# A change to a kernel

A Trainium2 kernel in raw Bass. Each change is traced through the code before it is run; then its result is given, and at the end why.

## The inputs

From the reference program:

~~~python
kernel_name = 'mk_audio_tower_d2_tok_audfeat512_r4_db443b'
~~~

The reference program's inputs, by name, type and shape:

~~~text
x: float32 [8, 4096, 128]
L0_tok_W: float32 [1, 128]
L0_tok_b: float32 [1]
L0_attn_ln_w: float32 [128]
L0_attn_Wc: float32 [128, 64]
L0_attn_Wqkv: float32 [64, 384]
L0_attn_Wreso: float32 [64, 16]
L0_attn_qn_w: float32 [32]
L0_attn_kn_w: float32 [32]
L0_attn_Wg: float32 [64, 128]
L0_attn_head_decay: float32 [4]
L0_attn_temperature: float32 [1]
L0_attn_Wp: float32 [128, 128]
L0_attn_mem_w: float32 [128]
L0_ffn_Wr: float32 [128, 8]
L0_ffn_br: float32 [8]
L0_ffn_W1: float32 [8, 128, 512]
L0_ffn_b1: float32 [8, 512]
L0_ffn_W2: float32 [8, 512, 128]
L0_ffn_b2: float32 [8, 128]
L1_attn_video_embeds: float32 [128, 64, 128]
L1_attn_Wq: float32 [128, 128]
L1_attn_bq: float32 [128]
L1_attn_Wk: float32 [128, 128]
L1_attn_bk: float32 [128]
L1_attn_Wv: float32 [128, 128]
L1_attn_bv: float32 [128]
L1_attn_Wo: float32 [128, 128]
L1_attn_bo: float32 [128]
L1_ffn_router_w: float32 [128, 8]
L1_ffn_w1: float32 [8, 128, 512]
L1_ffn_b1: float32 [8, 512]
L1_ffn_w2: float32 [8, 512, 128]
L1_ffn_b2: float32 [8, 128]
L1_ffn_gamma: float32 [8, 128]
L1_ffn_beta: float32 [8, 128]
~~~

## The kernel

This version passes the check below. Parts that the changes do not touch are left out, as marked.

~~~python
from contextlib import ExitStack
import numpy as np
import concourse.bass as bass
from concourse import mybir
F32 = mybir.dt.float32
F32R = mybir.dt.float32r
BF16 = mybir.dt.bfloat16
I32 = mybir.dt.int32
U32 = mybir.dt.uint32
ALU = mybir.AluOpType
ACT = mybir.ActivationFunctionType
X = mybir.AxisListType.X
ds = bass.ds
# ... lines 14 to 18 left out
G = N // P
# ... lines 20 to 23 left out
E, F = 8, 512
FC = F // P
VID, FR, H1, DH1 = 128, 64, 2, 64
KEYS = VID * FR
KC = 512
VC = KC // FR
NKC = KEYS // KC
SUB = KC // P
# ... lines 32 to 36 left out
def shape_constants():
# ... lines 38 to 67 left out
    return at, np.concatenate(list(cols.values()), 1).astype(np.float32)
# ... lines 69 to 89 left out
class Kept:
    def __init__(self, nc, ctx, has):
# ... lines 92 to 96 left out
        self.keys = sb("keys", [P, H1 * KEYS], F32R)
        self.values = sb("values", [P, H1, KEYS // P, DH1])
        self.wq2 = sb("wq2", [P, H1, P])
        self.wo2 = sb("wo2", [P, 2, D])
        self.bq2 = sb("bq2", [P, H1])
# ... lines 102 to 123 left out
class LayerNorm:
# ... lines 125 to 131 left out
    def statistics(self, dve, hidden):
        with dve.Fori(0, B) as b:
            for i in range(TB):
                dve.bn_stats(self.stats[:, ds(b * TB + i, 1), :].rearrange("p a d -> p (a d)"),
                             hidden[:, ds(b * TB + i, 1), :].rearrange("p a d -> p (a d)")).then_inc(self.steps, 1)
# ... lines 137 to 144 left out
    def batch(self, dve, b, s, hidden, used, ready):
        dve.wait_ge(used, b + 1)
        for i in range(TB):
            g = ds(b * TB + i, 1)
# ... lines 149 to 151 left out
def select_and_project(nc, a, K):
    with ExitStack() as ctx:
# ... lines 154 to 167 left out
        wk2 = sb("wk2", [P, H1, P])
        wvT = sb("wvT", [P, D])
        bk2 = sb("bk2", [P, H1])
        bv_all = sb("bv_all", [P, D])
        emb = sb("emb", [P, 4, SUB, D])
        embT = sb("embT", [P, 2, KC])
        psT = ps("psT", [P, 2, KC])
        psK = ps("psK", [P, H1, KC])
# ... lines 176 to 185 left out
        weights_landed = 16 * (7 + 4 * H1 + 2)
# ... lines 187 to 190 left out
        with nc.Block() as block:
            @block.sync
            def _(sp):
# ... lines 194 to 196 left out
                def load(c, s):
                    sp.dma_start(xbuf[:, s, :, :, :].rearrange("p f t d -> p f (t d)"),
                                 x_chunks[:, :, ds(c * CT * D, CT * D)]).then_inc(x_in[s], 16)
# ... lines 200 to 226 left out
            def _(dve):
                steps = Steps(dve, select_steps)
                dve.nop().then_inc(chunks_reduced, 2)
                dve.nop().then_inc(key_lows, H1)
# ... lines 231 to 234 left out
                with dve.Fori(0, TURNS) as it:
                    steps.turn(it, 2)
                    for s in range(4):
# ... lines 238 to 245 left out
                        dve.tensor_reduce(scores[:, :, ds(c * CT, CT)], prod[:, s % 2], X, ALU.add).then_inc(chunks_reduced, 1)
                        if s % 2 == 0:
                            dve.wait_ge(chunks_reduced, c + 3)
                        for h in range(H1):
                            dve.wait_ge(key_highs, c * H1 + h + 1)
                            cols = ds(c * KC + h * KEYS, KC)
# ... lines 252 to 254 left out
                        dve.tensor_tensor(K.values[:, :, ds(c * SUB, SUB), :].rearrange("p h t e -> p t h e"),
                                          psV[:, s % 2, :].rearrange("p (t h e) -> p t h e", t=SUB, h=H1),
                                          bv_all[:].rearrange("p (h e) -> p h e", h=H1)[:, None].to_broadcast([P, SUB, H1, DH1]),
# ... lines 258 to 270 left out
            def _(act):
# ... lines 272 to 277 left out
                for h in range(H1):
# ... lines 279 to 283 left out
                def load(c, s):
                    act.dma_start(emb[:, s], emb_rows[:, ds(c * SUB, SUB), :]).then_inc(emb_in[s], 16)
# ... lines 286 to 288 left out
                for h in range(H1):
                    for part in range(2):
                        half = slice(part * DH1, (part + 1) * DH1)
                        head = slice(h * DH1, (h + 1) * DH1)
                        act.activation(K.wq2[:, h, half], psT[:, 0, 0:D][:, head], ACT.Copy).then_inc(weightT_copied, 1)
                        act.activation(wk2[:, h, half], psT[:, 0, D:2 * D][:, head], ACT.Copy).then_inc(weightT_copied, 1)
                act.activation(wvT[:], psT[:, 0, 2 * D:3 * D], ACT.Copy).then_inc(weightT_copied, 1)
                for side in range(2):
                    act.activation(K.wo2[:, side, :], psT[:, side, 3 * D:4 * D], ACT.Copy).then_inc(weightT_copied, 1)
                def chunk(c, s, ahead):
                    act.wait_ge(embT_ready, c + 1)
                    act.activation(embT[:, s % 2, :], psT[:, s % 2, :], ACT.Copy).then_inc(embT_copied, 1)
                    if ahead:
                        load(c + 4, s)
                    for h in range(H1):
                        act.wait_ge(keys_ready, c * H1 + h + 1)
                        act.activation(K.keys[:, ds(c * KC + h * KEYS, KC)], psK[:, h, :], ACT.Identity,
# ... lines 306 to 312 left out
            def _(pe):
# ... lines 314 to 318 left out
                pe.wait_ge(weightT_copied, 4 * H1 + 3)
                with pe.Fori(0, TURNS) as it:
                    for s in range(4):
                        c = it * 4 + s
                        pe.wait_ge(emb_in[s], (it + 1) * 16)
                        for t in range(SUB):
# ... lines 325 to 327 left out
                        pe.wait_ge(key_lows, (c + 1) * H1)
                        for h in range(H1):
                            pe.matmul(psK[:, h, :], wk2[:, h, :], embT[:, s % 2, :], start=True, stop=True).then_inc(keys_ready, 1)
                        pe.wait_ge(values_done, c + 1)
                        for t in range(SUB):
# ... lines 333 to 341 left out
def retention(nc, a, K):
    with ExitStack() as ctx:
# ... lines 344 to 358 left out
        with ExitStack() as inner:
# ... lines 360 to 380 left out
            with nc.Block() as block:
                @block.sync
                def _(sp):
# ... lines 384 to 396 left out
                    sp.wait_ge(zeroed, 16 * sum(SLOT_TILES.values()) // E)
# ... lines 398 to 443 left out
                def _(act):
# ... lines 445 to 448 left out
                    def turned(b):
                        act.wait_ge(xnT_ready, b + 1)
                        act.activation(xnT[:], psT[:], ACT.Copy).then_inc(xnT_copied, 1)
# ... lines 452 to 454 left out
                    def keep(b, i):
                        g = b * TB + i
                        act.wait_ge(qkv_ready, g + 1)
                        row = qkv[:, ds(g, 1), :].rearrange("p a d -> p (a d)")
                        act.activation(row[:, 0:2 * D], psQ[:, i % 2, 0:2 * D], ACT.Copy)
                        act.activation(row[:, 2 * D:].rearrange("p (h e) -> p h e", h=H0)[:, :, 0:DH0],
                                       psQ[:, i % 2, 2 * D:3 * D].rearrange("p (h e) -> p h e", h=H0), ACT.Copy)
                        act.activation(params[:, ds(g, 1)].rearrange("p a h c -> p (a h c)"), psQ[:, i % 2, 3 * D:QKV], ACT.Copy).then_inc(qkv_copied, 1)
                    def batch(b, s, more=True):
# ... lines 464 to 472 left out
                        act.activation(gate_out[:, ds(b * TB, TB), :], psG[:, s], ACT.Silu).then_inc(gate_done, 1)
# ... lines 474 to 530 left out
        with ExitStack() as inner:
# ... lines 532 to 535 left out
            feature_steps, squared, exped, scaled, turned, lowered = (sem(n) for n in (
                "feature_steps", "squared", "exped", "qk_scaled", "rotated", "lowered"))
            qk_square_ready, qk_root_ready, features_ready = sem("qk_square_ready"), sem("qk_root_ready"), sem("features_ready")
            def queries_keys(b):
                return qkv[:, ds(b * TB, TB), 0:2 * D]
            with nc.Block() as block:
                @block.scalar
                def _(act):
                    def step(n, s, begins=True, ends=True):
# ... lines 545 to 548 left out
                        if ends:
                            act.wait_ge(lowered, n)
                            act.activation(t1[:, 1 - s], t1[:, 1 - s], ACT.Exp).then_inc(exped, 1)
# ... lines 552 to 576 left out
                def _(dve):
# ... lines 578 to 580 left out
                    def step(n, s, begins=True, ends=True):
# ... lines 582 to 601 left out
                        if ends:
                            dve.wait_ge(exped, n)
# ... lines 604 to 609 left out
                            tiles = ds((n - 1) * TB, TB)
                            values = qkv[:, tiles, 2 * D:].rearrange("p i (h e) -> p i h e", h=H0)[:, :, :, 0:DH0]
                            dve.tensor_tensor(values, values, gate[:, tiles, :][:, :, :, None].to_broadcast([P, TB, H0, DH0]),
# ... lines 613 to 621 left out
        with ExitStack() as inner:
# ... lines 623 to 650 left out
            with nc.Block() as block:
# ... lines 652 to 660 left out
                def _(act):
# ... lines 662 to 664 left out
                    def stage_tile(g, n, m):
                        act.wait_ge(qkT_ready, g + 1)
                        act.activation(stage[:, n % 2, :], qkv[:, ds(g, 1), 0:2 * D].rearrange("p a d -> p (a d)"), ACT.Copy).then_inc(staged, 1)
                    def spread(g, n, m):
                        act.wait_ge(qkT_ready, g + 3)
                        act.wait_ge(acc_ready, g + 1)
                        act.activation(qkT[:, n % 2, :], psQK[:, n % 2, 0:2 * P], ACT.Copy)
                        for h in range(H0):
                            r = slice(h * DH0, (h + 1) * DH0)
                            ins = act.activation(qdiag[r, n % 2, h, :], psQK[r, n % 2, 0:P], ACT.Copy)
                        ins.then_inc(qdiag_set, 1)
                    def copy_o(g, n, m):
                        act.wait_ge(oT_ready, g + 3)
                        act.wait_ge(y_ready, g + 1)
                        act.activation(oT[:, n % 2, :], psO[:, 0:P], ACT.Copy).then_inc(oT_copied, 1)
                    turns(act, (stage_tile, 0), (spread, 1), (copy_o, 4))
                @block.vector
                def _(dve):
# ... lines 683 to 713 left out
                    def finish(g, n, m):
# ... lines 715 to 717 left out
                        dve.scalar_tensor_tensor(y[:, n % 2, :], psY[:, 0:D], oroot[:, n % 2:n % 2 + 1], gate_out[:, ds(g, 1), :].rearrange("p a d -> p (a d)"),
                                                 ALU.mult, ALU.mult).then_inc(y_read, 1)
                        dve.wait_ge(y_read, g + 2)
                        row = K.hidden[:, ds(g, 1), :].rearrange("p a d -> p (a d)")
# ... lines 722 to 724 left out
                def _(pe):
# ... lines 726 to 729 left out
                    def values_of(g):
                        return qkv[:, ds(g, 1), 2 * D:].rearrange("p a d -> p (a d)")
# ... lines 732 to 766 left out
def route_and_mix(nc, a, K, top, out=None):
# ... lines 768 to 774 left out
    with ExitStack() as ctx:
# ... lines 776 to 788 left out
        with ExitStack() as inner:
# ... lines 790 to 795 left out
            logits = sbr("logits", [P, G, E])
# ... lines 797 to 815 left out
            with nc.Block() as block:
# ... lines 817 to 831 left out
                def _(act):
                    act.nop().then_inc(rows_kept, 2)
                    with act.Fori(0, B // 2) as it:
                        for s in range(2):
# ... lines 836 to 838 left out
                            act.activation(normT[:, s, :], psT[:, s, :], ACT.Copy).then_inc(normT_copied, 1)
                            act.activation(normed[:, ds(b * TB, TB), 0:D], norm.rows[:, s], ACT.Copy).then_inc(rows_kept, 1)
# ... lines 841 to 855 left out
                def _(pe):
# ... lines 857 to 864 left out
                    def rate(b, s):
                        pe.wait_ge(normT_copied, b + 1)
                        for i in range(TB):
                            mm = pe.matmul(psR[:, ds(b * (TB * E) + i * E, E)], normT[:, s, i * P:(i + 1) * P], router[:], start=True, stop=True,
# ... lines 869 to 887 left out
                def _(dve):
# ... lines 889 to 899 left out
                    steps.then(dve.tensor_tensor(logits[:], psR[:, 0:G * E].rearrange("p (g e) -> p g e", e=E),
# ... lines 901 to 903 left out
                    scores = logits
                    for k in range(top):
# ... lines 906 to 910 left out
                        if k < top - 1:
                            steps.then(dve.scalar_tensor_tensor(work[:], picked[k][:], -BIG, logits[:], ALU.mult, ALU.add))
# ... lines 913 to 915 left out
                    steps.mark(dve.tensor_copy(before[:], K.const("before")))
# ... lines 917 to 957 left out
        with ExitStack() as inner:
# ... lines 959 to 978 left out
            def slot_rows(ap, t):
                return ap[ds(t * P, PAIR * P), :].rearrange("(n p) d -> p n d", p=P)
            def expert(engine, t):
                return engine.value_load(owner[0:1, ds(t, 1)], min_val=0, max_val=E - 1)
            def experts(engine, first, n):
                return [expert(engine, first + k) for k in range(n)]
            with nc.Block() as block:
# ... lines 986 to 1025 left out
                def _(pe):
                    def first_product(t, s, e):
                        pe.matmul(psH[:, s % 2, :], rowsT[:, s % 2, :], w1[:].rearrange("p e f -> p (e f)")[:, ds(e * F, F)],
# ... lines 1029 to 1037 left out
                    def second_product(t, s, e, bank_used):
# ... lines 1039 to 1041 left out
                        for c in range(FC):
                            mm = pe.matmul(psY[:, s % 2, 0:D], hidT[:, s % 2, c * P:(c + 1) * P],
                                           w2[:].rearrange("p e c d -> p (e c d)")[:, ds(e * (FC * D) + c * D, D)],
# ... lines 1045 to 1072 left out
                def _(act):
                    def rows_copy(t, s):
                        act.wait_ge(rowsT_ready, t + 1)
                        act.activation(rowsT[:, s % 2, :], psX[:, 0:P], ACT.Copy).then_inc(rowsT_copied, 1)
                    def activate(t, s, e):
                        act.wait_ge(hidT_ready, t + 1)
                        flat = b1[:].rearrange("p c e -> p (c e)")
                        for c in range(FC):
                            ins = act.activation(hidT[:, s % 2, c * P:(c + 1) * P], psF[:, s % 2, c * P:(c + 1) * P], ACT.Relu,
                                                 bias=flat[:, ds(e + c * E, 1)])
# ... lines 1083 to 1099 left out
                def _(dve):
# ... lines 1101 to 1104 left out
                    def of_expert(table, e):
                        return table[:].rearrange("p e d -> p (e d)")[:, ds(e * D, D)]
# ... lines 1107 to 1181 left out
def cross_attention(nc, a, K):
    with ExitStack() as ctx:
# ... lines 1184 to 1189 left out
        with ExitStack() as inner:
# ... lines 1191 to 1194 left out
            with nc.Block() as block:
# ... lines 1196 to 1211 left out
                            pe.wait_ge(norm_ready, b + 1)
                            pe.wait_ge(normT_copied, b + 1)
                            for i in range(TB):
                                mm = pe.transpose(psT[:, s, i * P:(i + 1) * P], norm.rows[:, s, i, :], ident)
                            mm.then_inc(normT_ready, 1)
                @block.scalar
                def _(act):
                    act.nop().then_inc(normT_copied, 2)
                    with act.Fori(0, B // 2) as it:
                        for s in range(2):
                            b = it * 2 + s
                            act.wait_ge(normT_ready, b + 1)
                            act.activation(qT[:, ds(b * L, L)], psT[:, s, :], ACT.Copy).then_inc(normT_copied, 1)
        with ExitStack() as inner:
            sba, psa, _ = allocators(nc, inner, "attend")
            q_high = [sba(f"q_high{h}", [P, L], F32R) for h in range(H1)]
            q_low = [sba(f"q_low{h}", [P, L], F32R) for h in range(H1)]
            maxima = sba("maxima", [P, TB, VC], F32R)
            WR = 2 * TB
            weights = sba("weights", [P, WR, KC])
            sums, scales = sba("sums", [P, WR, VC]), sba("scales", [P, WR, VC])
            highT, lowT = sba("highT", [P, 2, 2, KC], F32R), sba("lowT", [P, 2, 2, KC], F32R)
            chunk_values = sba("chunk_values", [P, 2, SUB, 2, DH1], F32R)
            zero = sba("zero", [1, L])
            psL, psT = psa("psL", [P, TB, KC]), psa("psT", [P, 2, KC])
            psA = psa("psA", [P, L])
            psQ = psa("psQ", [P, L])
            zero_set, q_ready, q_highs, q_lows = sem("zero_set"), sem("q_ready"), sem("q_highs"), sem("q_lows")
            logits_ready, maxima_ready, shifted, exped = sem("logits_ready"), sem("maxima_ready"), sem("shifted"), sem("exped")
            summed, scales_ready, normalised = sem("summed"), sem("scales_ready"), sem("normalised")
            left_turned, right_turned, highs, right_reduced, left_lows, right_lows = (sem(n) for n in (
                "left_turned", "right_turned", "highs", "right_reduced", "left_lows", "right_lows"))
            value_highs, value_lows, pairs_mixed = sem("value_highs"), sem("value_lows"), sem("pairs_mixed")
            run_ready, run_copied = sem("run_ready"), sem("run_copied")
            LEFT, RIGHT = 0, 1
            AHEAD = 6
            def runs(engine, run):
                with engine.Fori(0, B) as b:
                    for h in range(H1):
                        run(b, h)
            def unit(b, h, c):
                return ((b * H1 + h) * NKC + c) * TB
            def pair(b, h, c):
                return ((b * H1 + h) * NKC + c) * 2
            def chunks(engine, b, h, chunk):
                chunk(0, 0)
                with engine.Fori(0, (NKC - 4) // 2) as i:
                    chunk(i * 2 + 1, 1)
                    chunk(i * 2 + 2, 0)
                for c in range(NKC - 3, NKC):
                    chunk(c, c % 2)
            def videos(ap):
                return ap.rearrange("p (v f) -> p v f", f=FR)
            with nc.Block() as block:
                @block.tensor
                def _(pe):
                    def project(h, cols):
                        pe.matmul(psQ[:], K.wq2[:, h, :], qT[:, cols], start=True, stop=True).then_inc(q_ready, 1)
                    def logits(h, s, key):
                        tile = slice(s * P, (s + 1) * P)
                        pe.matmul(psL[:, s, :], q_high[h][:, tile], K.keys[:, ds(key, KC)], start=True, stop=False, skip_group_check=True)
                        pe.matmul(psL[:, s, :], q_low[h][:, tile], K.keys[:, ds(key, KC)], start=False, stop=False,
                                  skip_group_check=True).then_inc(logits_ready, 1)
                    def shift(s):
                        pe.matmul(videos(psL[:, s, :]), K.neg_ident[:], maxima[:, s, :, None].to_broadcast([P, VC, FR]),
                                  start=False, stop=True, skip_group_check=True).then_inc(shifted, 1)
                    def turn_weights(w, side):
                        for t in range(2):
                            for k in (2 * side, 2 * side + 1):
                                at = (k % 2) * 2 * P + t * P
                                mm = pe.matmul(psT[:, side, at:at + P], weights[:, w + t, k * P:(k + 1) * P], ident, is_transpose=True,
                                               start=(at == 0), stop=False, skip_group_check=True)
                        return mm
                    def mix(j, half, parity, side):
                        for k in (2 * side, 2 * side + 1):
                            at = slice((k % 2) * 2 * P, (k % 2 + 1) * 2 * P)
                            value = chunk_values[:, parity, k].rearrange("p a e -> p (a e)")
                            for part in (highT, lowT):
                                mm = pe.matmul(psA[:, j * 2 * P:(j + 1) * 2 * P], value, part[:, half, side, at],
                                               start=False, stop=(k == SUB - 1), skip_group_check=True)
                        return mm
                    def pair_step(u, n, j, parity, head, key, begins, earlier):
                        w, newest = 4 * parity + 2 * j, (2 * j + AHEAD) % TB
                        pe.wait_ge(normalised, u + 2)
                        pe.wait_ge(left_lows, n + 1)
                        turn_weights(w, LEFT).then_inc(left_turned, 1)
                        pe.wait_ge(right_lows, n + 1)
                        turn_weights(w, RIGHT).then_inc(right_turned, 1)
                        pe.wait_ge(maxima_ready, u + AHEAD)
                        shift((newest + 3) % TB)
                        pe.wait_ge(exped, u + AHEAD - 3)
                        logits(head, newest, key)
                        if begins:
                            begins()
                        if earlier:
                            mix(*earlier, LEFT)
                            mix(*earlier, RIGHT).then_inc(pairs_mixed, 1)
                        pe.wait_ge(highs, 2 * n + 2)
                        pe.matmul(psT[:, RIGHT, :], K.neg_ident[:], highT[:, j, RIGHT, :], start=False, stop=True,
                                  skip_group_check=True).then_inc(right_reduced, 1)
                        pe.wait_ge(maxima_ready, u + AHEAD + 1)
                        shift(newest)
                        pe.wait_ge(exped, u + AHEAD - 2)
                        logits(head, newest + 1, key)
                    pe.nop().then_inc(pairs_mixed, 4)
                    pe.wait_ge(zero_set, 1)
                    project(0, slice(0, L))
                    pe.wait_ge(q_highs, 1)
                    pe.wait_ge(q_lows, 1)
                    for u in range(AHEAD):
                        if u >= 1:
                            pe.wait_ge(maxima_ready, u)
                            shift((u - 1) % TB)
                        if u >= TB:
                            pe.wait_ge(exped, u - 3)
                        logits(0, u % TB, u // TB * KC)
                    def run(b, h):
                        def begin():
                            project(1 - h, ds((b + h) * L, L))
                            pe.wait_ge(run_copied, b * H1 + h + 1)
                            pe.matmul(psA[:], zero[0:1, 0:P], zero[:], start=True, stop=False, skip_group_check=True)
                        def chunk(c, parity):
                            u, n = unit(b, h, c), pair(b, h, c)
                            at_end = isinstance(c, int)
                            first = at_end and c == 0
                            def target(ahead):
                                if at_end and c + ahead >= NKC:
                                    return 1 - h, (1 - h) * KEYS + (c + ahead - NKC) * KC
                                return h, h * KEYS + (c + ahead) * KC
                            pair_step(u, n, 0, parity, *target(1), begin if first else None, None if first else (1, 1, 1 - parity))
                            pe.wait_ge(value_lows, (b * H1 + h) * NKC + c + 1)
                            if at_end and c == NKC - 2:
                                pe.wait_ge(q_highs, b * H1 + h + 2)
                                pe.wait_ge(q_lows, b * H1 + h + 2)
                            pair_step(u + 2, n + 1, 1, parity, *target(2), None, (0, 0, parity))
                        chunks(pe, b, h, chunk)
                        pe.wait_ge(left_lows, pair(b, h, NKC) + 1)
                        pe.wait_ge(right_lows, pair(b, h, NKC) + 1)
                        mix(1, 1, 1, LEFT)
                        mm = mix(1, 1, 1, RIGHT)
                        mm.then_inc(pairs_mixed, 1)
                        pe.wait_ge(pairs_mixed, pair(b, h, NKC) + 4)
                        pe.nop().then_inc(run_ready, 1)
                    runs(pe, run)
                @block.vector
                def _(dve):
                    dve.memset(zero[:], 0.0).then_inc(zero_set, 1)
                    def low(h, n):
                        dve.wait_ge(q_highs, n)
                        dve.scalar_tensor_tensor(q_low[h][:], psQ[:], K.bq2[:, h:h + 1], q_high[h][:].bitcast(F32),
                                                 ALU.add, ALU.subtract).then_inc(q_lows, 1)
                    def maximum(s, u):
                        dve.wait_ge(logits_ready, u + 1)
                        dve.tensor_reduce(maxima[:, s, :], videos(psL[:, s, :]), X, ALU.max).then_inc(maxima_ready, 1)
                    def total(w, u):
                        dve.wait_ge(exped, u + 1)
                        dve.tensor_reduce(sums[:, w, :], videos(weights[:, w, :]), X, ALU.add).then_inc(summed, 1)
                    def reciprocal(w, u):
                        dve.wait_ge(summed, u + 1)
                        dve.reciprocal(scales[:, w, :], sums[:, w, :]).then_inc(scales_ready, 1)
                    def left_low(n, half):
                        dve.wait_ge(highs, 2 * n + 1)
                        dve.tensor_tensor(lowT[:, half, LEFT, :], psT[:, LEFT, :], highT[:, half, LEFT, :].bitcast(F32),
                                          ALU.subtract).then_inc(left_lows, 1)
                    def step(u, w, between=None):
# ... lines 1377 to 1391 stand in the diff
                            for j in range(2):
                                step(u + 2 * j, 4 * parity + 2 * j, (n + j, j))
                                if isinstance(c, int) and c == 0 and j == 0:
                                    low(1 - h, b * H1 + h + 2)
                                step(u + 2 * j + 1, 4 * parity + 2 * j + 1)
                        chunks(dve, b, h, chunk)
                    runs(dve, run)
                @block.scalar
                def _(act):
                    def high(h, n):
                        act.wait_ge(q_ready, n)
                        act.activation(q_high[h][:], psQ[:], ACT.Identity, bias=K.bq2[:, h:h + 1]).then_inc(q_highs, 1)
                    def exponential(w, u):
                        act.wait_ge(shifted, u + 1)
                        act.activation(weights[:, w, :], psL[:, w % TB, :], ACT.Exp, scale=float(DH1) ** -0.5).then_inc(exped, 1)
                    def high_half(n, half, side, turned):
                        act.wait_ge(turned, n + 1)
                        act.activation(highT[:, half, side, :], psT[:, side, :], ACT.Copy).then_inc(highs, 1)
                    def right_low(n, half):
                        act.wait_ge(right_reduced, n + 1)
                        act.activation(lowT[:, half, RIGHT, :], psT[:, RIGHT, :], ACT.Copy).then_inc(right_lows, 1)
                    act.nop().then_inc(right_lows, 1)
                    act.nop().then_inc(run_copied, 1)
                    high(0, 1)
                    for u in range(AHEAD - 1):
                        exponential(u, u)
# ... lines 1418 to 1426 stand in the diff
                                    high(1 - h, b * H1 + h + 2)
                                right_low(n + j, j)
                                exponential(w % WR, u + 2 * j + AHEAD)
                        chunks(act, b, h, chunk)
                        act.wait_ge(run_ready, b * H1 + h + 1)
                        act.activation(head_sums[h][:, ds(b * L, L)].rearrange("p (side r) -> p side r", side=2),
                                       psA[:].rearrange("p (r side) -> p side r", side=2), ACT.Copy,
                                       scale=1.0 / VID).then_inc(run_copied, 1)
                    runs(act, run)
                @block.gpsimd
                def _(pool):
                    def normalise(u, s):
                        pool.wait_ge(scales_ready, u + 1)
                        w = videos(weights[:, s, :])
                        pool.tensor_tensor(w, w, scales[:, s, :, None].to_broadcast([P, VC, FR]), ALU.mult).then_inc(normalised, 1)
                    def run(b, h):
# ... lines 1443 to 1451 stand in the diff
                                               ALU.subtract).then_inc(value_lows, 1)
                            normalise(4 * m + 2, 4 * parity + 2)
                            normalise(4 * m + 3, 4 * parity + 3)
                        chunks(pool, b, h, chunk)
                    runs(pool, run)
        with ExitStack() as inner:
            sbo, pso, _ = allocators(nc, inner, "crossout")
            psY = pso("psY", [P, 2, L])
            stage = sbo("stage", [P, 2, H1, 2, L // 2])
            bias_added, out_ready, out_added, staged = sem("bias_added"), sem("out_ready"), sem("out_added"), sem("staged")
            with nc.Block() as block:
                @block.gpsimd
                def _(pool):
                    with pool.Fori(0, B) as b:
                        rows = K.hidden[:, ds(b * TB, TB), :]
                        pool.tensor_tensor(rows, rows, K.bo_all[:, None, :].to_broadcast([P, TB, D]), ALU.add).then_inc(bias_added, 1)
                @block.scalar
                def _(act):
                    with act.Fori(0, B // 2) as it:
                        for s in range(2):
                            b = it * 2 + s
                            act.wait_ge(out_ready, b + 1)
                            for h in range(H1):
                                ins = act.activation(stage[:, s, h].rearrange("p side r -> p (side r)"), head_sums[h][:, ds(b * L, L)], ACT.Copy)
                            ins.then_inc(staged, 1)
                @block.tensor
                def _(pe):
                    pe.nop().then_inc(out_ready, 2)
                    with pe.Fori(0, B // 2) as it:
                        for s in range(2):
                            b = it * 2 + s
                            pe.wait_ge(staged, b + 1)
                            pe.wait_ge(out_added, b + 1)
                            for i in range(TB):
                                h, m = i // (TB // H1), i % (TB // H1)
                                for side in range(2):
                                    mm = pe.matmul(psY[:, s, i * D:(i + 1) * D], stage[:, s, h, side, m * P:(m + 1) * P], K.wo2[:, side, :],
                                                   start=(side == 0), stop=(side == 1), skip_group_check=True)
                            mm.then_inc(out_ready, 1)
                @block.vector
                def _(dve):
                    dve.nop().then_inc(out_added, 2)
                    with dve.Fori(0, B // 2) as it:
                        for s in range(2):
                            b = it * 2 + s
                            dve.wait_ge(bias_added, b + 1)
                            dve.wait_ge(out_ready, b + 3)
                            rows = K.hidden[:, ds(b * TB, TB), :].rearrange("p i d -> p (i d)")
                            dve.tensor_tensor(rows, rows, psY[:, s, :], ALU.add).then_inc(out_added, 1)
def audio_tower(nc, a, out, phases=9):
    with ExitStack() as ctx:
        K = Kept(nc, ctx, a)
        select_and_project(nc, a, K)
        if phases > 1:
            retention(nc, a, K)
        if phases > 2:
            route_and_mix(nc, a, K, 1)
        if phases > 3:
            cross_attention(nc, a, K)
        if phases > 4:
            route_and_mix(nc, a, K, 2, out)
        else:
            done = ctx.enter_context(nc.semaphore("debug_out"))
            with nc.Block() as block:
                @block.sync
                def _(sp):
                    sp.dma_start(out.rearrange("b (i p) d -> p (b i) d", p=P), K.hidden[:]).then_inc(done, 16)
                    sp.wait_ge(done, 16)
_OUT = ((B, L, D), "float32")
def kernel(**inputs):
    import numpy as _np
    import concourse.bacc as _bacc
    from concourse import mybir as _mybir
    from concourse.bass_utils import run_bass_kernel_spmd as _run
    nc = _bacc.Bacc("TRN2", target_bir_lowering=False, num_devices=1)
    arrays, aps = {}, {}
    for name, value in {**inputs, "shape_constants": CONSTANTS}.items():
        value = _np.ascontiguousarray(value)
        arrays[f"in_{name}_dram"] = value
        aps[name] = nc.dram_tensor(f"in_{name}_dram", value.shape, _mybir.dt.from_np(value.dtype), kind="ExternalInput").ap()
# ... lines 1532 to 1535 left out
~~~

## The check

Each version is built for the chip and then run in the instruction-level simulator with its race detector on. The run must end, and the outputs must be finite and agree with the reference within bounds. A version can fail by a data race, a semaphore race, a deadlock, NaN or inf, wrong values, a read of memory that it has not written, or a refusal by the build. The simulator fills memory that was never written with NaN and refuses most reads of bytes that still belong to an earlier tile.

## Change 1, to the kernel above

~~~diff
--- before.py
+++ after.py
@@ -1377,15 +1377,16 @@
                         maximum((w + AHEAD) % TB, u + AHEAD)
                         if between:
                             left_low(*between)
-                        total((w + AHEAD - 2) % WR, u + AHEAD - 2)
                         reciprocal((w + AHEAD - 2) % WR, u + AHEAD - 2)
+                        total((w + AHEAD - 1) % WR, u + AHEAD - 1)
                     dve.nop().then_inc(left_lows, 1)
                     low(0, 1)
                     for u in range(AHEAD):
                         maximum(u % TB, u)
                         if u >= 2:
-                            total(u - 2, u - 2)
                             reciprocal(u - 2, u - 2)
+                        if u >= 1:
+                            total(u - 1, u - 1)
                     def run(b, h):
                         def chunk(c, parity):
                             u, n = unit(b, h, c), pair(b, h, c)
@@ -1418,9 +1419,14 @@
                     def run(b, h):
                         def chunk(c, parity):
                             u, n = unit(b, h, c), pair(b, h, c)
+                            m = (b * H1 + h) * NKC + c
                             for j in range(2):
                                 w = 4 * parity + 2 * j + AHEAD
+                                if j == 0:
+                                    act.wait_ge(pairs_mixed, 2 * m + 2)
                                 high_half(n + j, j, LEFT, left_turned)
+                                if j == 0:
+                                    act.activation(chunk_values[:, parity, :, 0, :], K.values[:, h, ds(c * SUB, SUB), :], ACT.Copy).then_inc(value_highs, 1)
                                 high_half(n + j, j, RIGHT, right_turned)
                                 exponential((w - 1) % WR, u + 2 * j + AHEAD - 1)
                                 if isinstance(c, int) and c == 0 and j == 0:
@@ -1443,9 +1449,7 @@
                         def chunk(c, parity):
                             m = (b * H1 + h) * NKC + c
                             value = K.values[:, h, ds(c * SUB, SUB), :]
-                            pool.wait_ge(pairs_mixed, 2 * m + 2)
                             normalise(4 * m, 4 * parity)
-                            pool.tensor_copy(chunk_values[:, parity, :, 0, :], value).then_inc(value_highs, 1)
                             pool.wait_ge(value_highs, m + 1)
                             normalise(4 * m + 1, 4 * parity + 1)
                             pool.tensor_tensor(chunk_values[:, parity, :, 1, :], value, chunk_values[:, parity, :, 0, :].bitcast(F32),
~~~

### Trace

1. Hunks, in order.
 - Vector `step`: `total(u+AHEAD-2)` before `reciprocal` becomes `reciprocal` of unit u+4, then `total` of unit u+5. Touches `sums`, `scales`, `weights`, semaphores `summed`, `scales_ready`, `exped`.
 - Vector preamble: `reciprocal(u-2)` for u>=2, then `total(u-1)` for u>=1.
 - Scalar `chunk`: new `m`; a wait `pairs_mixed >= 2m+2` ahead of the LEFT `high_half` at j=0; after it, a Copy of `K.values` into `chunk_values[:, parity, :, 0, :]` that increments `value_highs`.
 - Pool `chunk`: the `pairs_mixed` wait and the `tensor_copy` are removed; `wait_ge(value_highs, m + 1)` stays between `normalise(4m)` and `normalise(4m+1)`.

2. Vector preamble by hand. u=0: maximum 0. u=1: maximum 1, total 0. u=2: maximum 2, reciprocal 0, total 1. u=5: maximum 5, reciprocal 3, total 4. Does each total find its exponential? Total 4 waits `exped >= 5`. Scalar runs units 0 to 4 in `for u in range(AHEAD - 1)`, and exponential 4 waits `shifted >= 5`. PE at u=5 does `shift(4)` after `maxima_ready >= 5`, which maximum 4 gave. PE's own wait there is `exped >= 2`. The preamble completes with summed=5, scales_ready=4.

3. Vector steady state. Step u=0: maximum 6, `left_low`, reciprocal 4 (`summed >= 5`, already issued), total 5 (`exped >= 6`). Step u: reciprocal u+4 follows total u+4 from the step before, so each sum precedes its reciprocal. Last step, with T units in all: total T+4 waits `exped >= T+5`; Scalar's last exponential is (T-2)+6 = T+4, so the count is reached. The reordering itself loses nothing at either end.

4. Are slots reused safely? Total u+5 writes the `sums` slot of unit u-3. Maximum u+6 before it depends on logits that PE issues after `normalised >= u+2` (u+1 on an odd step), and that covers the reciprocal of u-3. Slots close there.

5. Scalar's `pairs_mixed` wait. PE starts with a nop of 4, so finishing pair p gives p+5. Chunk m-2 ends with pair 2m-3, giving 2m+2: the wait covers the last readers of that parity. At m=0 it asks for 2 against 4 and passes. For later m, PE issues that mix in chunk m-1's first pair step or at a run's end, before anything Scalar still needs from chunk m. This wait does not block.

6. Pool's lost wait: does its write of half 1 still follow PE's readers? `value_highs >= m+1` comes from the Scalar copy, itself behind `pairs_mixed >= 2m+2`, so the order carries over. Operands: an SBUF-to-SBUF Copy on ScalarE into an F32R tile, as `highT` also is; legal.

7. Where does the copy sit against what Pool holds back? For b=0, h=0, c=0, m=0, u=0, n=0:
 - Pool: `normalise(0, 0)` needs `scales_ready >= 1`, present; normalised=1. Then `pool.wait_ge(value_highs, 1)`.
 - The only increment of `value_highs` is now Scalar's copy, which is issued after `high_half(0, 0, LEFT, left_turned)`.
 - That call does `act.wait_ge(turned, n + 1)`, that is `left_turned >= 1`.
 - `left_turned` rises only at PE's `turn_weights(w, LEFT).then_inc(left_turned, 1)`. The nops printed seed `left_lows`, `right_lows`, `run_copied` and `pairs_mixed`, not this one.
 - PE's `pair_step(0, ...)` begins `pe.wait_ge(normalised, u + 2)`, that is normalised >= 2, before that transpose.
 - The second increment of `normalised` is `normalise(4 * m + 1, ...)`, which Pool reaches only after the `value_highs` wait.

8. Can any other path break the ring? All five engine bodies of this block are printed. No seed exists for `normalised` or `value_highs`, and each engine's waits hold its later instructions in its own stream. Formerly Pool's own copy raised `value_highs` without Scalar, so the ring was open. Now it is Pool (value_highs) → Scalar (left_turned) → PE (normalised) → Pool, at the first chunk on every schedule. Vector also stops: step 0's maximum 6 waits `logits_ready >= 7`, and PE has issued six logits.

9. Weighing. The vector reordering, slot reuse and the moved `pairs_mixed` guard hold. The ring of step 7 is met at the first trip, with no dependence on timing, before any chunk value is used. Forecast: the version stops in `cross_attention`'s attend block, with Pool, Scalar, PE and Vector all waiting: a deadlock.

Verdict before the run: it deadlocks (chance of passing: 2 in 100).

### Result

The version deadlocked.

~~~text
DeadlockException: Deadlock detected!
simulate(): machine quiescent with 9 timeline(s) still parked — deadlock:
  Core 0: PL waits for ACT, ACT waits for PE, PE waits for PL.
  The program has branches, so an instruction said to be still to come may never run.
  Core 0: PL is stuck at I-9355 (RegisterAlu, just before kernel.py:1447): cross_value_highs (Sem240) is 0 and must be >= 1. ACT I-8779 (Activation, kernel.py:1429) would add 1, but comes 1 instruction after I-8778, where ACT is stuck; 11 more instructions would add to it.
  Core 0: ACT is stuck at I-8778 (Activation, kernel.py:1410): cross_left_turned (Sem234) is 0 and must be >= 1. PE I-6699 (Matmult, kernel.py:1282) would add 1, but comes 4 instructions after I-14267, where PE is stuck; 23 more instructions would add to it.
  Core 0: PE is stuck at I-14267 (FusedRegOps, just before kernel.py:1282): cross_normalised (Sem233) is 1 and must be >= 2. PL I-9350 (TensorTensor, kernel.py:1447) adds 1 on each pass of its loop, and PL is stuck in that loop at I-9355; 47 more instructions would add to it.
  Core 0: SP is stuck at I-9700 (EventSemaphore): barrier_Pool_Activation_PE_DVE_SP_release (Sem97) is 0 and must be >= 1. PL I-9703 (EventSemaphore)
~~~

## Trying a fix

Step 7 found this ring. In the message PL waits at cross_value_highs 0 of 1, ACT at cross_left_turned 0 of 1, and PE at cross_normalised 1 of 2. A repair has to raise the count to 2 without Scalar; moving Pool's wait below `normalise(4 * m + 1, ...)` does so and keeps the copy where the change put it.

~~~diff
--- before.py
+++ after.py
@@ -1451,6 +1451,6 @@
                             value = K.values[:, h, ds(c * SUB, SUB), :]
                             normalise(4 * m, 4 * parity)
+                            normalise(4 * m + 1, 4 * parity + 1)
                             pool.wait_ge(value_highs, m + 1)
-                            normalise(4 * m + 1, 4 * parity + 1)
                             pool.tensor_tensor(chunk_values[:, parity, :, 1, :], value, chunk_values[:, parity, :, 0, :].bitcast(F32),
                                                ALU.subtract).then_inc(value_lows, 1)
~~~

Pool now brings `normalised` to 4m+2 from `scales_ready` alone, so PE turns the left half, Scalar copies and Pool resumes. The wait still stands before the subtraction that reads the copy, and PE reads values only after `value_lows`. The next copy follows `normalised >= 4m+6`, hence this wait. The main risk is a race that the deadlock hid, in the moved copy or the reordered sums; the traced orders show none. Chance of passing: 90 in 100.

The patched version passed the check.

The run confirms that the reordered waits end without a race in the simulator; the patched version was not run on a chip. It cures the fault and gives up no part of the change. No run tested the Vector reordering alone. "A repair has to raise the count to 2 without Scalar" is too strong: on the printed waits, issuing the Copy ahead of the LEFT `high_half`, behind its `pairs_mixed` wait, would open the ring as well.

## Why change 1 failed

The deciding rule comes from the code: each engine passes its waits in stream order, and none of the three semaphores in the ring has a seed. Before the change, Pool's own `tensor_copy` stood ahead of its `value_highs` wait, so at the first trip that wait needed nothing from Scalar's `chunk`.

A chip would hang too (not run): the Trainium skill's page on debugging hangs lists an unsatisfiable set of semaphore waits as a usual cause.

The trace in hindsight. The forecast was right, by the real cause; step 7 decided it.

Step 8 is false in "All five engine bodies of this block are printed": the attend block has four bodies, tensor, vector, scalar and gpsimd. The message shows SP only at the barrier release, so the ring is unaffected.

The other numbers recount correctly: `summed` 5 and `scales_ready` 4 after the preamble, p+5 after pair p, T+5 for the last total. The patched version keeps the Vector reordering, Scalar's Copy and its `pairs_mixed` wait, and its pass agrees with steps 2 to 6. Step 8's Vector stop agrees with the code, but the printed message does not show it. Step 4's slot arithmetic takes `TB` as 4, whose definition is left out; the printed indices, such as `4 * m` beside `unit`, agree with it. The ring of step 7 rests on printed lines alone.

To carry over. When an increment moves to another engine, list every wait that now precedes it in that engine's stream, and follow each back to see whether it depends on an instruction that stands behind the wait for the moved increment, starting from the first trip's seeded values. A dependence on what stands ahead of that wait does no harm: in the patched version the copy still depends on Pool's first two normalisations.
